# Final image's store moved wholly to the SP queue, with a reordered start-up of the loads

A Trainium2 kernel in raw Bass, reviewed for correctness before it was run.

## The reference

~~~python
import numpy as np
import jax
import jax.numpy as jnp
def _softmax(x, axis=-1):
    return jax.nn.softmax(x, axis=axis)
def _gelu(x):
    return jax.nn.gelu(x, approximate=True)
def _silu(x):
    return jax.nn.silu(x)
def _sigmoid(x):
    return jax.nn.sigmoid(x)
def _layernorm(x, axis=-1, eps=1e-5):
    m = jnp.mean(x, axis=axis, keepdims=True)
    v = jnp.var(x, axis=axis, keepdims=True)
    return (x - m) / jnp.sqrt(v + eps)
def _scatter_add(tgt, idx, src, axis=0):
    return tgt.at[idx].add(src)
def _segment_sum(src, seg, n):
    return jax.ops.segment_sum(src, seg, n)
kernel_name = 'mk_conv_preact_d1_conv_nchw32_a35970'
def setup_inputs(seed: int = 0):
    np.random.seed(seed)
    _w = jnp.asarray
    def _rec_inputs():
        import jax
        import jax.numpy as jnp
        _gk = jax.random.key(seed)
        x = -0.0002928 + 1 * jax.random.normal(jax.random.fold_in(_gk, 1), (8, 32, 128, 128), jnp.float32)
        return x
    x = _rec_inputs()
    def _L0_conv_setup():
        import jax, jax.numpy as jnp
        import numpy as np
        key = jax.random.key(seed)
        k1, k2, k3 = jax.random.split(key, 3)
        x = jax.random.normal(k1, (8, 32, 128, 128), dtype=jnp.float32)
        weight = jax.random.normal(k2, (32, 32, 3, 3), dtype=jnp.float32)
        bias = jax.random.normal(k3, (32,), dtype=jnp.float32)
        return {'x': x, 'weight': weight, 'bias': bias, 'stride': 1, 'padding': 1}
    _L0_conv_all = _L0_conv_setup()
    _L0_conv_in = {k: v for k, v in _L0_conv_all.items() if k in ('weight', 'bias', )}
    del _L0_conv_all
    return {
        "x": x,
        "L0_conv_weight": _L0_conv_in["weight"],
        "L0_conv_bias": _L0_conv_in["bias"],
    }
def reference(x, L0_conv_weight, L0_conv_bias):
    import jax
    import jax.numpy as jnp
    def _L0_conv_ref(x, weight, bias, stride, padding):
        import jax, jax.numpy as jnp
        import numpy as np
        B, C, H, W = x.shape
        O, _, K, _ = weight.shape
        fft_H = 2 ** int(np.ceil(np.log2(H + K - 1)))
        fft_W = 2 ** int(np.ceil(np.log2(W + K - 1)))
        px = jnp.pad(x, ((0, 0), (0, 0), (0, fft_H - H), (0, fft_W - W)))
        fx = jnp.fft.fft2(px, norm='ortho')
        pw = jnp.pad(weight, ((0, 0), (0, 0), (0, fft_H - K), (0, fft_W - K)))
        wf = jnp.fft.fft2(pw, norm='ortho')
        fout = jnp.einsum('bihw,oihw->bohw', fx, wf)
        sp = jnp.fft.ifft2(fout, norm='ortho').real
        out_h = (H + 2 * padding - K) // stride + 1
        out_w = (W + 2 * padding - K) // stride + 1
        sh = (fft_H - out_h) // 2
        sw = (fft_W - out_w) // 2
        out = sp[:, :, sh:sh + out_h, sw:sw + out_w]
        return out + bias[None, :, None, None]
    def _gn(v, G=16, eps=1e-5):
        B_, C_, H_, W_ = v.shape
        g = v.reshape(B_, G, C_ // G, H_, W_)
        m = jnp.mean(g, axis=(2, 3, 4), keepdims=True)
        s = jnp.var(g, axis=(2, 3, 4), keepdims=True)
        return ((g - m) / jnp.sqrt(s + eps)).reshape(v.shape)
    def _ln_c(v, eps=1e-6):
        m = jnp.mean(v, axis=1, keepdims=True)
        s = jnp.var(v, axis=1, keepdims=True)
        return (v - m) / jnp.sqrt(s + eps)
    def _ln_t(v, eps=1e-5):
        m = jnp.mean(v, axis=-1, keepdims=True)
        s = jnp.var(v, axis=-1, keepdims=True)
        return (v - m) / jnp.sqrt(s + eps)
    def _to_tokens(v):
        B_, C_, H_, W_ = v.shape
        return v.reshape(B_, C_, H_ * W_).transpose(0, 2, 1)
    def _from_tokens(t, like):
        B_, C_, H_, W_ = like.shape
        return t.transpose(0, 2, 1).reshape(B_, C_, H_, W_)
    x = x + _L0_conv_ref(_gn(x), L0_conv_weight, L0_conv_bias, 1, 1)
    return x
~~~

## The kernel before

This version passed the check below.

~~~python
import concourse.bass as bass
from concourse import mybir
F32 = mybir.dt.float32
AF = mybir.ActivationFunctionType
ALU = mybir.AluOpType
P = 128
EPS = 1e-5
FFT = 256
FILL = 8
BANK = 512
LANDED = 16
class Queues:
    def __init__(self, nc):
        self.nc = nc
        self.names = {"pe": nc.tensor, "dve": nc.vector, "act": nc.scalar, "pool": nc.gpsimd, "sp": nc.sync}
        self.sems = {}
        self.done = {}
        self.seen = {name: {} for name in self.names}
        self.kept = None
        for name in self.names:
            if name != "sp":
                self.sems[name] = nc.alloc_semaphore(f"done_{name}")
                self.done[name] = 0
    def semaphore(self, name):
        self.sems[name] = self.nc.alloc_semaphore(name)
        self.done[name] = 0
    def _learn(self, name, token):
        for of, value in token.items():
            self.seen[name][of] = max(self.seen[name].get(of, 0), value)
    def __call__(self, name, emit, *needs, mark=False, adds=None):
        engine, seen = self.names[name], self.seen[name]
        if name == "pe" and self.kept is not None:
            self.kept.append((emit, [(of, token[of]) for token, of in needs if seen.get(of, 0) < token[of]], mark))
            for token, of in needs:
                self._learn(name, token)
            if not mark:
                return None
            self.done[name] += 1
            return {**seen, name: self.done[name]}, name
        waits = {}
        for token, of in needs:
            if seen.get(of, 0) < token[of]:
                waits[of] = max(waits.get(of, 0), token[of])
        for token, of in needs:
            self._learn(name, token)
        waits = list(waits.items())
        for of, value in waits[:-1]:
            engine.wait_ge(self.sems[of], value)
        op = emit(engine)
        if waits:
            of, value = waits[-1]
            op.wait_op(self.sems[of], value, "sem-ge")
        if adds is not None:
            of, by = adds, LANDED
        elif mark:
            of, by = name, int(mark)
        else:
            return None
        op.then_inc(self.sems[of], by)
        self.done[of] += by
        return {**seen, of: self.done[of]}, of
    @staticmethod
    def ahead(token, by):
        token, of = token
        return {**token, of: token[of] - by}, of
    def emit_loop(self, times, steps):
        kept, self.kept = self.kept, None
        size = len(kept) // times
        assert size * times == len(kept)
        rounds = [kept[k * size : (k + 1) * size] for k in range(times)]
        seen, plan = {}, []
        for place in range(size):
            waits = {}
            for k in range(times):
                assert rounds[k][place][2] == rounds[0][place][2]
                for of, value in rounds[k][place][1]:
                    value -= k * steps[of]
                    if value > seen.get(of, 0):
                        seen[of] = waits[of] = value
            plan.append(waits)
        for waits in plan:
            for of, value in waits.items():
                assert 0 < value and value + (times - 1) * steps[of] <= self.done[of], (of, value)
        engine = self.names["pe"]
        values, at = {}, {}
        for of in steps:
            first = next(plan[place][of] for place in range(size) if of in plan[place])
            values[of] = engine.alloc_register(f"value_{of}")
            at[of] = first
            engine.reg_mov(values[of], at[of])
        begin = dict(at)
        with engine.Fori(0, times):
            for place in range(size):
                emit, _, mark = rounds[0][place]
                for of, value in plan[place].items():
                    if value != at[of]:
                        engine.reg_add(values[of], values[of], value - at[of])
                        at[of] = value
                    engine.wait_ge(self.sems[of], values[of])
                op = emit(engine)
                if mark:
                    op.then_inc(self.sems["pe"], 1)
            for of in steps:
                engine.reg_add(values[of], values[of], begin[of] + steps[of] - at[of])
def conv_preact_kernel(nc: bass.Bass, x: bass.AP, wb: bass.AP, out: bass.AP):
    NPAIR, _, _, H, W = x.shape
    B = 2 * NPAIR
    C = P // 4
    LO = (FFT - 2 * H) // 4 - 1
    N = H - LO
    ROWS = 11
    NCHUNK = N // ROWS
    REST = 6
    MOST = 126
    def sbuf(name, *shape):
        return nc.alloc_sbuf_tensor(name, list(shape), F32).ap()
    def psum(name, *shape):
        return nc.alloc_psum_tensor(name, list(shape), F32).ap()
    put = Queues(nc)
    pairs = [sbuf(f"x{pair}", P, 2, H, W) for pair in range(NPAIR)]
    xts = [pairs[img // 2][:, img % 2] for img in range(B)]
    wb_sb = sbuf("wb_sb", *wb.shape)
    loaded = {}
    def load(to, of, by="sp"):
        name = f"load{len(put.sems)}"
        put.semaphore(name)
        return put(by, lambda e: e.dma_start(to, of), adds=name)
    loaded[0] = []
    for half in range(2):
        rows = slice(half * H // 2, (half + 1) * H // 2)
        loaded[0].append((rows.stop, load(xts[0][:, rows, :], x[0, :, 0, rows, :])))
        if half == 0:
            weights_in = load(wb_sb, wb, by="act")
    for img in range(1, 4):
        loaded[img] = [(H, load(xts[img], x[img // 2, :, img % 2]))]
    for pair in range(2, NPAIR):
        loaded[2 * pair] = loaded[2 * pair + 1] = [(H, load(pairs[pair], x[pair]))]
    def rows_in(img, last):
        return [token for k, (_, token) in enumerate(loaded[img]) if k == 0 or loaded[img][k - 1][0] < last]
    NUMBERS = 8 * H * W
    pair = sbuf("pair", P, P // 2, 2)
    w_sb = sbuf("w_sb", P, 4 * P)
    eps = sbuf("eps", P, 1)
    half = sbuf("half", P, 2 * C)
    avg = sbuf("avg", P, P)
    warm = sbuf("warm", P, 1)
    idle = sbuf("idle", P, 1)
    bias_sb = sbuf("bias_sb", P, 1)
    turn = sbuf("turn", 6, 2, 4)[:, :, 0:2]
    eps_ok = put("pool", lambda e: e.memset(eps, EPS * FFT * FFT), mark=True)
    pair_ok = put("pool", lambda e: e.memset(pair, 1.0 / NUMBERS), mark=True)
    for step, base in ((-1, 0), (1, 1)):
        pair_ok = put(
            "pool",
            lambda e: e.affine_select(
                out=pair, in_=pair, pattern=[[2 * step, P // 2], [0, 2]], base=base,
                channel_multiplier=-step, compare_op=ALU.is_ge, fill=0.0,
            ),
            pair_ok, mark=True,
        )
    pair2 = pair.rearrange("p a b -> p (a b)")
    pair_ok = put(
        "pool", lambda e: e.tensor_add(half, pair2[:, 0 : 2 * C], pair2[:, 2 * C : 4 * C]), pair_ok, mark=True
    )
    avg_ok = put(
        "pool",
        lambda e: e.tensor_add(
            avg.rearrange("p (q c) -> p q c", q=4), *(
                half[:, k * C : (k + 1) * C].unsqueeze(1).to_broadcast([P, 4, C]) for k in range(2)
            )
        ),
        pair_ok, mark=True,
    )
    put("act", lambda e: e.activation(warm, eps, AF.Sqrt), eps_ok)
    gs = [sbuf(f"g{k}", P, N, N) for k in range(2)]
    first_sums = sbuf("first_sums", P, 2, 2)
    sums = [sbuf(f"sums{k}", P, 3) for k in range(2)]
    unused = sbuf("unused", P, H * W)
    origins = [sbuf(f"origin{img}", P, 1) for img in range(B)]
    squares = [sbuf(f"square{img}", P, 1) for img in range(B)]
    variances = [sbuf(f"var{img}", P, 1) for img in range(B)]
    stds = [sbuf(f"std{img}", P, 1) for img in range(B)]
    rstds = [sbuf(f"rstd{img}", P, 2) for img in range(B)]
    pss = [psum(f"ps{k}", P, NCHUNK, BANK) for k in range(2)]
    ps_ms = psum("ps_m", P, BANK)
    ps_w = psum("ps_w", P, BANK)
    first_ok, pilot_ok, origin_ok, sums_ok, group_ok, means_read = {}, {}, {}, {}, {}, {}
    normal, conv_ok, biased, added = {}, {}, {}, {}
    def take_first(img, *needs):
        first_ok[img] = put(
            "pool", lambda e: e.tensor_copy(sums[(img - 1) % 2][:, 2:3], xts[img][:, 0, 0:1]),
            *rows_in(img, 1), *needs, *([group_ok[img - 3]] if img > 3 else []), mark=True,
        )
    def pilot(img):
        pilot_ok[img] = put(
            "pe", lambda e: e.matmul(ps_w[:, img : img + 1], avg, xts[img][:, 0, 0:1], start=True, stop=True),
            *rows_in(img, 1), avg_ok, mark=True,
        )
    def to_sum(img, part):
        return first_sums[:, part, :] if img == 0 else sums[img % 2]
    def parts(img):
        return [slice(0, H // 2), slice(H // 2, H)] if img == 0 else [slice(0, H)]
    def sum_up(img):
        sums_ok.setdefault(img, [])
        for k, rows in enumerate(parts(img)):
            piece = xts[img][:, rows, :].rearrange("p h w -> p (h w)")
            sums_ok[img].append(
                put(
                    "dve",
                    lambda e: e.tensor_reduce(to_sum(img, k)[:, 0:1], piece, mybir.AxisListType.X, ALU.add),
                    *rows_in(img, rows.stop), *([group_ok[img - 2]] if img > 1 else []), mark=True,
                )
            )
    def pilot_back(img):
        of = ps_w[:, img : img + 1] if img < 2 else ps_ms[:, 2:3]
        origin_ok[img] = put(
            "act",
            lambda e: e.activation(origins[img], of, AF.Identity, scale=-float(NUMBERS // 8)),
            pilot_ok[img] if img < 2 else group_ok[img - 1], mark=True,
        )
    def sum_squares(img):
        sums_ok.setdefault(img, [])
        for k, rows in enumerate(parts(img)):
            piece = xts[img][:, rows, :].rearrange("p h w -> p (h w)")
            sums_ok[img].append(
                put(
                    "act",
                    lambda e: e.activation(
                        unused[:, rows.start * W : rows.stop * W], piece, AF.Square, bias=origins[img],
                        accum_out=to_sum(img, k)[:, 1:2],
                    ),
                    origin_ok[img], *rows_in(img, rows.stop), *([group_ok[img - 2]] if img > 1 else []), mark=True,
                )
            )
    def group(img, part=0):
        last = len(parts(img)) - 1
        of = to_sum(img, part)
        ok = put(
            "pe",
            lambda e: e.matmul(
                ps_ms[:, 0 : of.shape[1]], avg, of, start=(part == 0), stop=(part == last)
            ),
            *(sums_ok[img][part :: last + 1]), *([first_ok[img + 1]] if img and img + 1 < B else []),
            avg_ok, *means_read.get(img - 1, ()), mark=part == last,
        )
        if part == last:
            group_ok[img] = ok
    def take_std(img):
        square_ok = put(
            "act",
            lambda e: e.activation(squares[img], ps_ms[:, 0:1], AF.Square, bias=origins[img]),
            group_ok[img], origin_ok[img], mark=True,
        )
        var_ok = put(
            "dve",
            lambda e: e.tensor_scalar(variances[img], ps_ms[:, 1:2], squares[img], None, op0=ALU.subtract),
            square_ok, mark=True,
        )
        std_ok = put(
            "act",
            lambda e: e.activation(stds[img], variances[img], AF.Sqrt, bias=eps, scale=float(FFT * FFT)),
            var_ok, mark=True,
        )
        rstd_ok = put("dve", lambda e: e.reciprocal(rstds[img][:, 0:1], stds[img]), std_ok, mark=True)
        shift_ok = put(
            "dve",
            lambda e: e.tensor_scalar(
                rstds[img][:, 1:2], ps_ms[:, 0:1], rstds[img][:, 0:1], -1.0, op0=ALU.mult, op1=ALU.mult
            ),
            rstd_ok, mark=True,
        )
        means_read[img] = (shift_ok,)
    def normalize(img):
        xt, g, rstd = xts[img], gs[img % 2], rstds[img]
        normal[img] = []
        if img + 1 == B:
            ok = put(
                "act",
                lambda e: e.activation(
                    g, xt[:, LO:H, LO:W], AF.Identity, bias=rstd[:, 1:2], scale=rstd[:, 0:1]
                ),
                *means_read[img], *rows_in(img, H), *conv_ok.get(img - 2, ()), mark=3,
            )
            normal[img] = [put.ahead(ok, 2), put.ahead(ok, 1)]
            sums_ok[B] = [ok, put("dve", lambda e: e.tensor_copy(idle, eps), eps_ok, mark=True)]
            return
        for rows in (slice(0, ROWS + 1), slice(ROWS + 1, N)) if img == 0 else (slice(0, N),):
            ok = put(
                "act",
                lambda e: e.activation(
                    g[:, rows, :], xt[:, LO + rows.start : LO + rows.stop, LO:W], AF.Identity,
                    bias=rstd[:, 1:2], scale=rstd[:, 0:1],
                ),
                *means_read[img], *rows_in(img, H), *conv_ok.get(img - 2, ()), mark=rows.start == 0,
            )
            if ok:
                normal[img].append(ok)
        pilot_back(img + 1)
        normal[img].append(origin_ok[img + 1])
    def add_bias(*imgs):
        xt = pairs[imgs[0] // 2] if len(imgs) == 2 else xts[imgs[0]].unsqueeze(1)
        low = xt[:, :, N:H, :].rearrange("p b h w -> p b (h w)")
        right = xt[:, :, 0:N, N:W]
        free = [token for img in imgs for token in (*normal[img], *sums_ok[img])]
        free += [bias_ok] + ([warm_ok] if 0 in imgs else [])
        marks = (len(imgs) == 2 or imgs[0] >= B - 2, True)
        tokens = [
            put("pool", lambda e: e.tensor_scalar(part, part, 1.0, bias_sb, op0=ALU.mult, op1=ALU.add), *free, mark=mark)
            for part, mark in zip((low, right), marks)
        ]
        for img in imgs:
            biased[img] = [token for token in tokens if token]
    def multiply(img, n, products=range(4)):
        g = gs[img % 2]
        ps = pss[img % 2][:, n, 0 : ROWS * N].rearrange("p (r w) -> p r w", w=N)
        for k in products:
            dr, dc = k // 2, k % 2
            rows = min(ROWS, N - dr - n * ROWS)
            top = n * ROWS + dr
            needs = [normal[img][min(n, 1)]] + added.get(img - 2, [])
            ok = put(
                "pe",
                lambda e, k=k, dc=dc, rows=rows, top=top: e.matmul(
                    ps[:, 0:rows, 0 : N - dc], w_sb[:, k * P : (k + 1) * P],
                    g[:, top : top + rows, dc:N],
                    start=(k == 0), stop=(k == 3),
                ),
                *needs, mark=k == 3,
            )
        if ok:
            conv_ok[img] = [ok]
    def add(img, first, last):
        part = xts[img][:, first * ROWS : last * ROWS, 0:N].rearrange("p (n r) w -> p n r w", r=ROWS)
        ps = pss[img % 2][:, first:last, 0 : ROWS * N].rearrange("p n (r w) -> p n r w", w=N)
        ok = put(
            "dve",
            lambda e: e.scalar_tensor_tensor(part, in0=ps, scalar=bias_sb, in1=part, op0=ALU.add, op1=ALU.add),
            *conv_ok[img], bias_ok, mark=True,
        )
        added.setdefault(img, []).append(ok)
    put.semaphore("stored")
    put.semaphore("moved")
    def store(to, of, *needs, by="sp"):
        return put(by, lambda e: e.dma_start(to, of), *needs, adds="moved" if by == "pool" else "stored")
    def finished(*imgs):
        return [token for img in imgs for token in (*biased[img], *added[img])]
    def keep_warm(first, times, *needs):
        piece = xts[0][:, first : first + FILL, :].rearrange("p h w -> p (h w)")
        for _ in range(times):
            ok = put(
                "pe", lambda e: e.matmul(pss[1][:, 0, :], avg, piece, start=True, stop=True),
                *rows_in(0, first + FILL), *needs, mark=True,
            )
        return ok
    pilot(0)
    pilot_back(0)
    sum_up(0)
    sum_squares(0)
    keep_warm(0, 2)
    group(0, 0)
    taps = wb_sb[:, 0 : 15 * C].rearrange("p (a b o) -> p a b o", a=5, b=3)
    w5 = w_sb.rearrange("p (dr dc r k) -> p dr dc r k", dr=2, dc=2, r=2)
    places = {
        0: ((0, slice(0, 1), slice(2, 3)), (1, slice(0, 2), slice(0, 2))),
        1: ((0, slice(0, 2), slice(1, 3)), (1, slice(1, 2), slice(0, 1))),
    }
    w_zero = put("pool", lambda e: e.memset(w_sb, 0.0), mark=True)
    for q in range(4):
        rin, cin = q // 2, q % 2
        to = slice(q * C, (q + 1) * C)
        bias_ok = put("pool", lambda e: e.tensor_copy(bias_sb[to, :], wb_sb[:, 15 * C : 15 * C + 1]), weights_in, mark=True)
        for dc, c, b in places[cin]:
            w_ok = put(
                "pool",
                lambda e: e.tensor_copy(
                    w5[to, :, dc, :, c.start * C : c.stop * C],
                    taps[:, 1 - rin : 5 - rin, b, :].rearrange("p (dr r) b o -> p dr r (b o)", dr=2),
                ),
                w_zero, weights_in, mark=True,
            )
    group(0, 1)
    warm_ok = keep_warm(0, 1, w_ok)
    pilot(1)
    take_std(0)
    normalize(0)
    take_first(2, w_ok)
    turned = put(
        "pool", lambda e: e.dma_start(turn, wb[0:6, 0 : 2 * C].rearrange("p (a b) -> p a b", a=2)[:, :, 0:2]),
        adds="moved",
    )
    sum_squares(1)
    sum_up(1)
    for img in range(B):
        more = img + 1 < B
        put.kept = []
    for img in range(B):
        multiply(img, 0)
        multiply(img, 1, range(3))
        if img:
            add(img - 1, 0, NCHUNK)
            if img == 4:
                store(out[img // 2 - 1], pairs[img // 2 - 1], *finished(img - 2, img - 1))
            elif img > 4:
                store(out[(img - 1) // 2, :, (img - 1) % 2], xts[img - 1], *finished(img - 1))
        group(img + 1)
        multiply(img, 1, range(3, 4))
        if img + 1 < B:
            take_std(img + 1)
            normalize(img + 1)
            if img < B - 4:
                take_first(img + 3)
            if img == B - 5:
                take_first(img + 4)
            if img in (0, 2):
                add_bias(img, img + 1)
            elif img > 2:
                add_bias(img + 1)
        multiply(img, 2)
        if img + 2 < B:
            sum_squares(img + 2)
            sum_up(img + 2)
        if img == 2:
            store(out[0], pairs[0], sums_ok[4][1], *finished(0, 1))
    xt, to = xts[B - 1], out[NPAIR - 1, :, 1]
    last = xt[:, H - REST : H, :].rearrange("p h w -> p (h w)")
    rest = to[:, H - REST : H, :].rearrange("p h w -> p (h w)")
    most = rest[0:MOST, :].rearrange("(b a) n -> a b n", b=3)
    moved = store(most, last[0:MOST, :], biased[B - 1][0], turned, by="pool")
    store(to[:, N : H - REST, :], xt[:, N : H - REST, :], biased[B - 1][0])
    store(rest[MOST:P, :], last[MOST:P, :], biased[B - 1][0])
    add(B - 1, 0, 2)
    add(B - 1, 2, NCHUNK)
    stored = store(to[:, 0:N, :], xt[:, 0:N, :], biased[B - 1][1], *added[B - 1])
    put.emit_loop(NPAIR, {"act": 2 * 5, "dve": 2 * 5, "pool": 2 * 2})
    number = put.sems["moved"].num
    closed = put("pool", lambda e: e.dma_reset(range(number, number + 1)), moved, mark=True)
    put("sp", lambda e: e.wait_ge(put.sems["pool"], closed[0]["pool"]))
    seen = {**put.seen["sp"], "moved": put.done["moved"], "pool": put.done["pool"]}
    for of, value in stored[0].items():
        seen[of] = max(seen.get(of, 0), value)
    assert all(seen.get(of, 0) == done for of, done in put.done.items()), (seen, put.done)
    numbers = sorted(sem.num for sem in put.sems.values())
    assert numbers == list(range(numbers[0], numbers[0] + len(numbers)))
    end = nc.sync.sem_clear(range(numbers[0], numbers[-1] + 1))
    end.wait_op(put.sems["stored"], put.done["stored"], "sem-ge")
def kernel(x, L0_conv_weight, L0_conv_bias):
    import numpy as np
    import concourse.bacc as bacc
    from concourse.bass_utils import run_bass_kernel_spmd
    x = np.asarray(x)
    B, C, H, W = x.shape
    weight = np.asarray(L0_conv_weight)
    arrays = {
        "x_dram": np.ascontiguousarray(
            x.reshape(B // 2, 2, C, H // 2, 2, W // 2, 2).transpose(0, 4, 6, 2, 1, 3, 5)
        ).reshape(B // 2, 4 * C, 2, H // 2, W // 2),
        "wb_dram": np.concatenate(
            [
                np.insert(weight.transpose(1, 2, 3, 0)[:, [1, 2, 0, 1]], 2, 0, axis=1).reshape(C, 15 * C),
                np.asarray(L0_conv_bias).reshape(C, 1),
                np.zeros((C, 15), x.dtype),
            ],
            axis=1,
        ),
    }
    nc = bacc.Bacc("TRN2", target_bir_lowering=False, num_devices=1)
    args = [
        nc.dram_tensor(name, a.shape, mybir.dt.from_np(a.dtype), kind="ExternalInput").ap()
        for name, a in arrays.items()
    ]
    shape = arrays["x_dram"].shape
    args.append(nc.dram_tensor("out_dram", shape, F32, kind="ExternalOutput").ap())
    conv_preact_kernel(nc, *args)
    r = run_bass_kernel_spmd(nc, [arrays], core_ids=[0])
    out = np.array(r.results[0]["out_dram"]).reshape(B // 2, P, 2, H // 2, W // 2)
    last = out[-1, :126, 1, -6:]
    last[:] = last.reshape(3, 42, *last.shape[1:]).transpose(1, 0, 2, 3).reshape(last.shape)
    out = out.reshape(B // 2, 2, 2, C, 2, H // 2, W // 2)
    return np.ascontiguousarray(out.transpose(0, 4, 3, 5, 1, 6, 2)).reshape(B, C, H, W)
~~~

## The change

The kernel applies group normalisation and a 2×2-phase convolution with a residual add to eight images, using hand-placed semaphores and a rolled TensorE loop. This version drops the GpSimd-issued piece of the last store, together with its warm-up DMA, its `dma_reset` and the row permutation that the host undid, so that SP issues every store. It also issues the weight load first, starts the image loads after the `eps` memset, and holds the first pair's store for the ScalarE sum of image 4 instead of the VectorE one.

~~~diff
--- before.py
+++ after.py
@@ -109,10 +109,8 @@
     LO = (FFT - 2 * H) // 4 - 1
     N = H - LO
     ROWS = 11
     NCHUNK = N // ROWS
-    REST = 6
-    MOST = 126
     def sbuf(name, *shape):
         return nc.alloc_sbuf_tensor(name, list(shape), F32).ap()
     def psum(name, *shape):
         return nc.alloc_psum_tensor(name, list(shape), F32).ap()
@@ -120,18 +118,19 @@
     pairs = [sbuf(f"x{pair}", P, 2, H, W) for pair in range(NPAIR)]
     xts = [pairs[img // 2][:, img % 2] for img in range(B)]
     wb_sb = sbuf("wb_sb", *wb.shape)
     loaded = {}
-    def load(to, of, by="sp"):
+    def load(to, of, *needs, by="sp"):
         name = f"load{len(put.sems)}"
         put.semaphore(name)
-        return put(by, lambda e: e.dma_start(to, of), adds=name)
+        return put(by, lambda e: e.dma_start(to, of), *needs, adds=name)
+    weights_in = load(wb_sb, wb, by="act")
+    eps = sbuf("eps", P, 1)
+    eps_ok = put("pool", lambda e: e.memset(eps, EPS * FFT * FFT), mark=True)
     loaded[0] = []
     for half in range(2):
         rows = slice(half * H // 2, (half + 1) * H // 2)
-        loaded[0].append((rows.stop, load(xts[0][:, rows, :], x[0, :, 0, rows, :])))
-        if half == 0:
-            weights_in = load(wb_sb, wb, by="act")
+        loaded[0].append((rows.stop, load(xts[0][:, rows, :], x[0, :, 0, rows, :], eps_ok)))
     for img in range(1, 4):
         loaded[img] = [(H, load(xts[img], x[img // 2, :, img % 2]))]
     for pair in range(2, NPAIR):
         loaded[2 * pair] = loaded[2 * pair + 1] = [(H, load(pairs[pair], x[pair]))]
@@ -139,16 +138,13 @@
         return [token for k, (_, token) in enumerate(loaded[img]) if k == 0 or loaded[img][k - 1][0] < last]
     NUMBERS = 8 * H * W
     pair = sbuf("pair", P, P // 2, 2)
     w_sb = sbuf("w_sb", P, 4 * P)
-    eps = sbuf("eps", P, 1)
     half = sbuf("half", P, 2 * C)
     avg = sbuf("avg", P, P)
     warm = sbuf("warm", P, 1)
     idle = sbuf("idle", P, 1)
     bias_sb = sbuf("bias_sb", P, 1)
-    turn = sbuf("turn", 6, 2, 4)[:, :, 0:2]
-    eps_ok = put("pool", lambda e: e.memset(eps, EPS * FFT * FFT), mark=True)
     pair_ok = put("pool", lambda e: e.memset(pair, 1.0 / NUMBERS), mark=True)
     for step, base in ((-1, 0), (1, 1)):
         pair_ok = put(
             "pool",
@@ -338,11 +334,10 @@
             *conv_ok[img], bias_ok, mark=True,
         )
         added.setdefault(img, []).append(ok)
     put.semaphore("stored")
-    put.semaphore("moved")
-    def store(to, of, *needs, by="sp"):
-        return put(by, lambda e: e.dma_start(to, of), *needs, adds="moved" if by == "pool" else "stored")
+    def store(to, of, *needs):
+        return put("sp", lambda e: e.dma_start(to, of), *needs, adds="stored")
     def finished(*imgs):
         return [token for img in imgs for token in (*biased[img], *added[img])]
     def keep_warm(first, times, *needs):
         piece = xts[0][:, first : first + FILL, :].rearrange("p h w -> p (h w)")
@@ -383,12 +378,8 @@
     pilot(1)
     take_std(0)
     normalize(0)
     take_first(2, w_ok)
-    turned = put(
-        "pool", lambda e: e.dma_start(turn, wb[0:6, 0 : 2 * C].rearrange("p (a b) -> p a b", a=2)[:, :, 0:2]),
-        adds="moved",
-    )
     sum_squares(1)
     sum_up(1)
     for img in range(B):
         more = img + 1 < B
@@ -419,24 +410,16 @@
         if img + 2 < B:
             sum_squares(img + 2)
             sum_up(img + 2)
         if img == 2:
-            store(out[0], pairs[0], sums_ok[4][1], *finished(0, 1))
+            store(out[0], pairs[0], sums_ok[4][0], *finished(0, 1))
     xt, to = xts[B - 1], out[NPAIR - 1, :, 1]
-    last = xt[:, H - REST : H, :].rearrange("p h w -> p (h w)")
-    rest = to[:, H - REST : H, :].rearrange("p h w -> p (h w)")
-    most = rest[0:MOST, :].rearrange("(b a) n -> a b n", b=3)
-    moved = store(most, last[0:MOST, :], biased[B - 1][0], turned, by="pool")
-    store(to[:, N : H - REST, :], xt[:, N : H - REST, :], biased[B - 1][0])
-    store(rest[MOST:P, :], last[MOST:P, :], biased[B - 1][0])
+    store(to[:, N:H, :], xt[:, N:H, :], biased[B - 1][0])
     add(B - 1, 0, 2)
     add(B - 1, 2, NCHUNK)
     stored = store(to[:, 0:N, :], xt[:, 0:N, :], biased[B - 1][1], *added[B - 1])
     put.emit_loop(NPAIR, {"act": 2 * 5, "dve": 2 * 5, "pool": 2 * 2})
-    number = put.sems["moved"].num
-    closed = put("pool", lambda e: e.dma_reset(range(number, number + 1)), moved, mark=True)
-    put("sp", lambda e: e.wait_ge(put.sems["pool"], closed[0]["pool"]))
-    seen = {**put.seen["sp"], "moved": put.done["moved"], "pool": put.done["pool"]}
+    seen = dict(put.seen["sp"])
     for of, value in stored[0].items():
         seen[of] = max(seen.get(of, 0), value)
     assert all(seen.get(of, 0) == done for of, done in put.done.items()), (seen, put.done)
     numbers = sorted(sem.num for sem in put.sems.values())
@@ -472,8 +455,6 @@
     args.append(nc.dram_tensor("out_dram", shape, F32, kind="ExternalOutput").ap())
     conv_preact_kernel(nc, *args)
     r = run_bass_kernel_spmd(nc, [arrays], core_ids=[0])
     out = np.array(r.results[0]["out_dram"]).reshape(B // 2, P, 2, H // 2, W // 2)
-    last = out[-1, :126, 1, -6:]
-    last[:] = last.reshape(3, 42, *last.shape[1:]).transpose(1, 0, 2, 3).reshape(last.shape)
     out = out.reshape(B // 2, 2, 2, C, 2, H // 2, W // 2)
     return np.ascontiguousarray(out.transpose(0, 4, 3, 5, 1, 6, 2)).reshape(B, C, H, W)
~~~

## The check

The check is the build for the chip, then a run in the instruction-level simulator with its race detector on. The run must end, and the outputs must be finite and agree with the reference within bounds. The ways it can end:

A. it passes
B. a data race: two accesses to the same memory (SBUF, PSUM or DRAM) that nothing orders, a PSUM bank conflict among them
C. a semaphore race: a wait that different increments can meet, or an increment or clear that is not ordered with a wait and can change what the wait sees
D. deadlock or hang: instructions wait on each other for ever, whether the build finds the cycle, the simulator stops, or the run times out
E. NaN or inf turns up in an output or on the way
F. wrong values: finite, but they differ from the reference by more than the check allows
G. a read of memory that was never written or still holds another tile's data, or an access out of bounds
H. the build refuses the kernel: no space, an operand or instruction that the hardware rules do not allow, or a check of the builder such as low-precision accumulation
I. the chip stops the program with an error

## The review, before the run

**Sizes.** H = W = 64, LO = 31, N = 33, ROWS = 11, NCHUNK = 3, B = 8.

**Start-up.**
- `eps_ok` is Pool's first mark (value 1), and that memset waits for nothing.
- SP's first `dma_start` waits for `done_pool` ≥ 1, and the later loads follow it in SP's queue. No Pool work before that mark needs a load, so there is no cycle.
- `weights_in` is issued from ACT with no need and has its own semaphore. Every load keeps its own semaphore.
- The image load tokens now also carry `pool: 1`. This could only drop waits on the `eps` memset. ACT still waits for it directly at `warm`, and DVE's `idle` copy comes after DVE has taken `bias_ok`.

**Store of pair 0.** `sum_squares(4)` runs before `sum_up(4)`, so `sums_ok[4][0]` is the ACT token and exists when the store is traced.
- The store reads `pairs[0]`. Its writers are two loads for image 0, one for image 1, the Pool bias adds and the DVE adds.
- `finished(0, 1)` names both `add_bias(0, 1)` marks, `added[0]` and `added[1]` directly. The loads are ordered through those tokens.
- The old VectorE need was later than `added[1]` and protected no byte of this source, so the swap only moves the issue time.
- ACT reaches `sum_squares(4)` without anything from this store. Its needs are `origin_ok[4]`, `group_ok[2]` and a load already queued ahead on SP.

**Last image.**
- `store(to[:, N:H, :], ..., biased[B - 1][0])` reads rows 33–63. These are exactly the `low` region that this token covers, and `marks` is (True, True) for image 7.
- The last store reads rows 0–32 after `biased[7][1]` and both `added[7]` tokens. Rows 33–63 are not written again, and the two DRAM ranges are disjoint.
- All of `out` is covered: pairs 0 and 1, images 4, 5 and 6, then the two pieces of 7.
- The kernel's `(b a) n -> a b n` permutation and the host's inverse are both gone, so the layout agrees.

**Semaphore totals (the least trusted place).** The removed `closed` wait had given SP Pool's final count, so the closing assertion has to hold without it.
- Pool marks: 6 for set-up, 1 for `w_zero`, 12 for bias and weights, 1 for `take_first(2)`, 5 further `take_first`, and 10 in `add_bias`. The total is 35.
- The last Pool mark is `biased[7][1]` = 35, which the final store waits for.
- DVE's last mark is the second `add(7, ...)`, also awaited.
- PE's last mark reaches SP through `conv_ok[7]` and that add.
- ACT's last mark counts 3. `group(8)` takes the full token from `sums_ok[8]`, and later PE marks carry it to SP.
- Each load is carried by its consumers' tokens. `weights_in` comes through Pool.
- `stored` is 7 × 16 = 112 and is awaited only as that total, on `end`.
- Every wait on every engine precedes a mark that SP has seen, so `sem_clear` is ordered after all of them. No Pool instruction follows mark 35.
- `moved` was the last semaphore allocated, so the range stays contiguous.

**TensorE loop.** `turned` and `closed` aside, Pool issues the same marks in the same order, and `turned` never counted on `done_pool`. The values, the steps of 10, 10 and 4, and the bound against `done` are therefore unchanged in `emit_loop`.

**Space and operands.** SBUF use is about 160 KiB per partition. PSUM still takes 3 + 3 + 1 + 1 = 8 banks. Moving `eps` shifts fp32 tensors by multiples of 4 bytes, which meets the element-alignment rule in the Trainium skill's "SBUF — State Buffer". With no Pool DMA left, there is no Pool queue to reset.

**Names and numerics.** `REST`, `MOST`, `turn`, `turned` and `moved` have no remaining uses. The loop variable `half` is rebound only after its last use. The arithmetic is untouched.

Chances: A 93%, B 2%, C 2%, D 0.5%, E 0.25%, F 0.5%, G 0.25%, H 1%, I 0.5%.

Forecast: A

## The result

The version passed the check. It also gave the right result on a Trainium2 chip.

## Which parts matter

Each of these was run through the same check:

- the change without its part at lines 342 to 344 (from `put.semaphore("moved")`) of the kernel before: passed the check

## Why

The change removes more ordering than it adds, so the question is whether anything still leaned on what went. The points below are read from the code; only the runs reported were made.

**Image loads behind `eps_ok`.** `eps_ok` is mark 1 of Pool, from a memset with no need, and it stands before the image loads in code order. SP's first `dma_start` waits for `done_pool` ≥ 1, and nothing Pool does before that mark needs an image. No cycle can form. A mark that stood behind Pool work reading an image would have closed one (not run).

The image load tokens now also carry `pool: 1`. That is true knowledge, because the load was issued after the wait. ACT still waits for the memset itself at `put("act", lambda e: e.activation(warm, eps, AF.Sqrt), eps_ok)`.

**Store of pair 0.** The bytes are protected by `*finished(0, 1)`, which lists both Pool bias adds and both VectorE adds. The other need went from `sums_ok[4][1]` to `sums_ok[4][0]`. For image 4 the code calls `sum_squares` before `sum_up`, so entry 0 is the ACT token. Neither sum touches `pairs[0]`, so the swap only moves the issue time.

**Stores of the last image.** `store(to[:, N:H, :], xt[:, N:H, :], biased[B - 1][0])` covers rows 33 to 63, which are exactly the `low` part behind that token. Rows 0 to 32 follow after `biased[B - 1][1], *added[B - 1]`. The kernel's `(b a) n -> a b n` reordering and the host's inverse left together. Dropping only one of them would have left rows of image 7 permuted: finite but wrong values (not run).

**The closing clear.** `closed` used to give SP Pool's final count. Now SP gets it from the last store:
- Pool makes 6 + 1 + 12 + 1 + 5 + 10 = 35 marks, and `biased[7][1]` is mark 35.
- The second `add` of image 7 is VectorE's last mark, and SP waits for it.
- That add needs `conv_ok[7]`, the last PE mark, for which VectorE already waits at the first `add` of image 7.
- PE took ACT's full count through `group(8)`, whose need `sums_ok[8]` holds the token that `mark=3` returns before `put.ahead` lowers it.

The line `assert all(seen.get(of, 0) == done for of, done in put.done.items())` checks these totals during the build, and the build went through. Had the last store named `biased[B - 1][0]` instead, SP would have known Pool only to 34 and this assertion would have stopped the build (not run).

**`stored`.** Seven stores share one semaphore, 7 × 16 = 112, and only `end` waits on it, for the total. The Trainium skill's "DMA: Bandwidth & Descriptors" says that intermediate counts do not tell which data landed when transfers share a semaphore. No intermediate count is used here.

**TensorE loop.** `closed` was marked after `emit_loop`, and `turned` counted on `moved`. Neither could change the values the loop waits for.

**The part run.** With lines 342 to 344 kept as they were, the kernel also passed. `moved` then never counts: its `done` is 0, which satisfies the assertion, and its number stays in the contiguous range that is cleared. All stores take the default `by="sp"`. Removing that part is therefore tidying and carries no correctness.

**Not settled.** The other parts were not run alone. No printed run says whether the load order or the swapped sum changes the time, or how the kernel behaves on repeated executions.

## On a chip

The version also gave the right result on a Trainium2 chip, so the gap between simulator and chip is closed for that run. What stays open is other DMA timings and repeated executions after the final `sem_clear`; nothing shown covers them. The wait for the full 112 on `stored` rests on the skill page "DMA: Bandwidth & Descriptors", which takes only the full count as proof that the data landed.

## The review in hindsight

The forecast of A was right. The deciding step was the semaphore count under "Semaphore totals": Pool's 35 marks were added up line by line, and the last one was tied to `biased[7][1]`, a need of the final store. That showed the removed `closed` wait was replaced by an existing one.

The ACT count was the easiest to get wrong, since `normal[7]` holds only tokens lowered by `put.ahead`. The review found the full token in `sums_ok[8]`, through `group(8)` and PE.

It also checked the row permutation in kernel and host, where a one-sided edit would have hurt, and the index into `sums_ok[4]`, whose meaning depends on call order. The run with the `moved` lines kept agrees with its remark that `moved` was the last semaphore allocated. No real flaw shows.

## What to carry to other kernels

When a change removes an engine's last wait before a semaphore clear, recount every engine's marks and name the remaining wait that carries each final value to the clearing engine. When a store is rerouted, check that its needs cover every writer of its source, and that any layout change in the kernel is undone or dropped on the host as well. A DMA semaphore shared by several transfers in flight should be waited on only for its full total.
